# A change to a kernel

A Trainium2 kernel in raw Bass. Each change is traced through the code before it is run; then its result is given, and at the end why.

## The inputs

From the reference program:

~~~python
kernel_name = 'mk_sandwich_d1_jaxref_r8_62fee7'
~~~

The reference program's inputs, by name, type and shape:

~~~text
L0_attn_x: float32 [32, 256, 128]
L0_attn_Wq: float32 [128, 1024]
L0_attn_Wk: float32 [128, 1024]
L0_attn_Wv: float32 [128, 1024]
L0_attn_Wo: float32 [1024, 128]
L0_attn_Wf: float32 [128, 16]
L0_attn_bf: float32 [16]
L0_attn_Wg: float32 [128, 1024]
L0_attn_qnw: float32 [1024]
L0_attn_knw: float32 [1024]
L0_attn_onw: float32 [64]
L0_attn_kconv_w: float32 [1024, 4]
L0_attn_vconv_w: float32 [1024, 4]
L0_ffn_n1_w: float32 [128]
L0_ffn_n2_w: float32 [128]
L0_ffn_wq: float32 [128, 128]
L0_ffn_wk: float32 [128, 128]
L0_ffn_wv: float32 [128, 128]
L0_ffn_wo: float32 [128, 128]
L0_ffn_qn_w: float32 [8]
L0_ffn_kn_w: float32 [8]
L0_ffn_gate_w: float32 [4, 128]
L0_ffn_e0_up: float32 [256, 128]
L0_ffn_e0_down: float32 [128, 256]
L0_ffn_e1_w1: float32 [256, 128]
L0_ffn_e1_w2: float32 [256, 128]
L0_ffn_e1_down: float32 [128, 256]
L0_ffn_e2_l1: float32 [256, 128]
L0_ffn_e2_l2: float32 [256, 256]
L0_ffn_e2_l3: float32 [256, 256]
L0_ffn_e2_l4: float32 [128, 256]
L0_ffn_e3_down: float32 [128, 128]
L0_ffn_e3_up: float32 [256, 128]
L0_ffn_e3_out: float32 [128, 256]
~~~

## The kernel

This version passes the check below. Parts that the changes do not touch are left out, as marked.

~~~python
from contextlib import ExitStack
import numpy as np
import concourse.bass as bass
from concourse import mybir
F32 = mybir.dt.float32
F16 = mybir.dt.float16
I32 = mybir.dt.int32
BF16 = mybir.dt.bfloat16
ALU = mybir.AluOpType
ACT = mybir.ActivationFunctionType
X = mybir.AxisListType.X
P = 128
D = 128
T = 256
TT = T // P
H, DH = 16, 64
C = H * DH
CT = C // P
TAPS = 4
HB, DB = 16, 8
SLOT = 32
NE = 4
HID = 256
MUTE = 32
PAIRS = H // 2
HALF = 512
# ... lines 27 to 35 left out
SERIES = [1.0 / (2 * k + 1) for k in range(8, 0, -1)]
WORK = ([("A", "k00"), ("A", "k01"), ("A", "k10"), ("A", "k11"), ("B", "kpT"), ("B", "qpT")]
        + [("A", n) for n in ("kT0", "qT0", "kT1", "qT1", "kT2", "qT2", "kT3", "qT3")]
        + [("B", "oB0"), ("B", "oB1"), ("B", "aT"), ("E", "down0"), ("E", "down1"), ("B", "wo0"), ("B", "wo1"),
# ... lines 40 to 46 stand in the diff
BLOCKS_AHEAD = {"X": 2, "A": 1, "B": 0, "E": -1}
class Segment:
    def __init__(self, n, offset):
        self.n, self.offset = n, offset
    def of(self, signal, n):
        return self.offset[signal.block] * signal.per + n
    def at(self, block, signal, n):
        return self.offset[block] * signal.per + n
class Signal:
    def __init__(self, sem, block, per):
        self.sem, self.block, self.per = sem, block, per
class Ring:
    def __init__(self, size, uses, segments):
        self.size, self.at, n = size, {}, 0
        self.names = [name for _, name in uses]
        for seg in segments:
# ... lines 63 to 66 left out
    def place(self, seg, name):
        n = self.at[seg.n, name]
        return n % self.size, n // self.size
def build(nc, x_in, w, out):
    NB = x_in.shape[0]
    periods = range(-BLOCKS_AHEAD["X"], NB - BLOCKS_AHEAD["E"])
    segments = [Segment(n, {block: i + ahead for block, ahead in BLOCKS_AHEAD.items() if 0 <= i + ahead < NB})
                for n, i in enumerate(periods)]
    with ExitStack() as ctx:
# ... lines 76 to 81 left out
        def signal(name, block, per):
            return Signal(sem(name), block, per)
        work_banks = [psum(f"work{i}", [P, HALF]) for i in range(2)]
        score_banks = [psum(f"scores{i}", [P, 2, HALF]) for i in range(2)]
# ... lines 86 to 88 left out
        identb = sb("identb", [P, P], BF16)
        mask = sb("mask", [P, P], BF16)
        tri = sb("tri", [P, T])
        before = sb("before", [P, TT, NE, NE])
# ... lines 93 to 106 left out
        up0, up1, up2, l1 = (sb(n, [P, 2, HID], F16) for n in ("e0_upT", "e1_w1T", "e1_w2T", "e2_l1T"))
        l2, l3 = (sb(n, [P, 2, 2, HID], F16) for n in ("e2_l2T", "e2_l3T"))
        e3d = sb("e3_downT", [P, 2, D], F16)
        e3u = sb("e3_upT", [P, 2, HID], F16)
# ... lines 111 to 126 left out
        k_turned = pair(region(3))
        q_turned = [channels(o_sb[:].rearrange("p t h d -> p t (h d)")[:, a, 0:C].bitcast(F16)) for a in range(2)]
# ... lines 129 to 137 left out
        probs = [sb(f"probs{i}", [P, 2, 3 * P]) for i in range(2)]
# ... lines 139 to 141 left out
        k2 = sb("k2", [P, 2, CT, T], F16)
        q2 = sb("q2", [P, 2, CT, T], F16)
# ... lines 144 to 173 left out
        qTb = sb("qTb", [P, 4, 4, T], F16)
# ... lines 175 to 189 left out
        h0, h1 = (hid01[:, 2 * i * T:2 * (i + 1) * T].bitcast(F16).rearrange("p (a c t) -> p a c t", a=2, c=2)
                  for i in range(2))
        outT_b = region(2)[:, 0:1024].rearrange("p (g t) -> p g t", g=4)
        h2a, h2b, h3b = (sb(f"hid{i}", [P, 2, 2, T], F16) for i in range(3))
        h2c = h2a
        h3a = sb("h3a", [P, 2, 1, T], F16)
# ... lines 196 to 223 left out
        q_summed = signal("q_summed", "A", 4)
        k_summed = signal("k_summed", "A", 4)
        qk_scale = signal("qk_scale", "A", 2 + ROOT_STEPS)
# ... lines 227 to 232 stand in the diff
        o_normed = signal("o_normed", "A", TT)
        y_ready = signal("y_ready", "A", TT)
        o_stats = signal("o_stats", "B", 4)
# ... lines 236 to 247 left out
        h1_hi, h1_lo = signal("h1_hi", "B", 1), signal("h1_lo", "B", 1)
# ... lines 249 to 251 left out
        qk_summed = signal("qk_summed", "B", 1)
        b_scale = signal("b_scale", "B", 1 + ROOT_STEPS)
        qk_normed = signal("qk_normed", "B", 1)
# ... lines 255 to 261 stand in the diff
        x2_head = signal("x2_head", "B", 1)
        x2_squared = signal("x2_squared", "B", 1)
        x2_summed = signal("x2_summed", "B", 1)
# ... lines 265 to 283 left out
        score_ring = Ring(2, SCORES, segments)
        probs_ring = Ring(2, ATTENTION, segments)
        scores_ready = [sem(f"scores_ready{i}") for i in range(2)]
        scores_read = [sem(f"scores_read{i}") for i in range(2)]
        probs_used = [sem(f"probs_used{i}") for i in range(2)]
        work_filled = [sem(f"work_filled{i}") for i in range(4)] + scores_ready
        work_freed = [sem(f"work_freed{i}") for i in range(4)] + scores_read
# ... lines 291 to 293 left out
        def place(seg, name):
            ring = ring_of(name)
            slot, before_it = ring.place(seg, name)
            return slot + {id(work): 0, id(spare): 2, id(score_ring): 4}[id(ring)], before_it
# ... lines 298 to 300 left out
        def used(seg, name):
            slot, before_it = place(seg, name)
            return work_freed[slot], before_it + 1
        def wait_used(eng, seg, names):
            latest = {}
            for name in names:
                latest[place(seg, name)[0]] = name
            for name in latest.values():
                eng.wait_ge(*used(seg, name))
# ... lines 310 to 312 left out
        def run(engine, *stages):
            for seg in segments:
                for block, stage in stages:
                    if block in seg.offset:
                        stage(seg)
# ... lines 318 to 327 left out
        at = [0]
# ... lines 329 to 343 left out
        at[0] = max(at[0], 2048)
# ... lines 345 to 368 left out
        def _(sp):
# ... lines 370 to 383 left out
                sp.wait_ge(x1_ready.sem, seg.at("A", x1_ready, 0))
                sp.dma_start(x_keep[:], tokens_of(x_in, b)).then_inc(x_copied.sem, 16)
            def move_cum(seg):
# ... lines 387 to 395 left out
                for i, at_row in enumerate(decay_rows):
                    sp.dma_start(q2[at_row:at_row + 3, i], src[i]).then_inc(decay_loaded.sem, 16)
                    sp.dma_start(k2[at_row + 3:at_row + 6, i], src[i]).then_inc(decay_loaded.sem, 16)
            def stack_unit(seg, name, turned, u, done, nat_of_hi, cross_of_hi, nat_of_lo, cross_of_lo):
# ... lines 400 to 402 left out
                for dst in nat_of_hi:
                    sp.dma_start(dst[lower, 0, cs], turned_hi[lower, cs]).then_inc(done[u].sem, 16)
                    sp.dma_start(dst[upper, 1, cs], turned_hi[upper, cs]).then_inc(done[u].sem, 16)
                for dst in cross_of_hi:
                    sp.dma_start(dst[upper, 0, cs], turned_hi[lower, cs]).then_inc(done[u].sem, 16)
                    sp.dma_start(dst[lower, 1, cs], turned_hi[upper, cs]).then_inc(done[u].sem, 16)
                sp.wait_ge(*used(seg, name))
                for dst in nat_of_lo:
                    sp.dma_start(dst[lower, 0, cs], turned_lo[lower, cs]).then_inc(done[u].sem, 16)
                    sp.dma_start(dst[upper, 1, cs], turned_lo[upper, cs]).then_inc(done[u].sem, 16)
                for dst in cross_of_lo:
                    sp.dma_start(dst[upper, 0, cs], turned_lo[lower, cs]).then_inc(done[u].sem, 16)
                    sp.dma_start(dst[lower, 1, cs], turned_lo[upper, cs]).then_inc(done[u].sem, 16)
            def stack_k(seg, u):
                stack_unit(seg, f"kT{u}", k_turned, u, k_stacked, (k1, k2), (), (), (k1,))
# ... lines 418 to 423 left out
                sp.dma_start(tokens_of(out, b), x1_keep[:]).then_inc(out_stored.sem, 16)
            run(sp, ("X", load_x), ("A", load_residual), ("A", stack), ("E", store), ("X", move_cum))
            sp.wait_ge(out_stored.sem, 16 * NB)
# ... lines 427 to 433 stand in the diff
            def step(ins):
                steps[0] += 1
                ins.then_inc(pool_init, 1)
                pool.wait_ge(pool_init, steps[0])
            step(pool.memset(ident[:], 1.0))
            step(pool.affine_select(out=ident[:], in_=ident[:], compare_op=ALU.is_equal, fill=0.0, base=0,
                                    pattern=[[-1, P]], channel_multiplier=1))
            step(pool.tensor_copy(ident16[:], ident[:]))
            step(pool.tensor_copy(identb[:], ident[:]))
            step(pool.memset(tri[:], 1.0))
            step(pool.affine_select(out=tri[:], in_=tri[:], compare_op=ALU.is_ge, fill=0.0, base=0,
                                    pattern=[[1, T]], channel_multiplier=-1))
            step(pool.memset(mask[:], 0.0))
            step(pool.affine_select(out=mask[:], in_=mask[:], compare_op=ALU.is_ge, fill=MASKED, base=0,
                                    pattern=[[1, P]], channel_multiplier=-1))
            step(pool.memset(before[:], 1.0))
            step(pool.affine_select(out=before[:], in_=before[:], compare_op=ALU.is_gt, fill=0.0, base=0,
                                    pattern=[[0, TT], [1, NE], [-1, NE]], channel_multiplier=0))
# ... lines 452 to 472 left out
            def rsqrt(seg, done, n, dst, src, name, tmp):
                cols = src.shape[-1]
                pool.tensor_tensor(tmp, src, eps[name][:, 0:cols], ALU.add).then_inc(done.sem, 1)
                pool.wait_ge(done.sem, seg.of(done, n))
                pool.tensor_tensor(dst, tmp, mhalf[:, 0:cols], ALU.pow).then_inc(done.sem, 1)
# ... lines 478 to 480 left out
            def square_k(t, half):
                def stage(seg):
                    lo = half * HALF
                    pool.wait_ge(*used(seg, f"k{t}{half}"))
                    pool.tensor_tensor(ksq[:, t, lo:lo + HALF], ks[:, t, lo:lo + HALF], ks[:, t, lo:lo + HALF],
                                       ALU.mult).then_inc(k_squared.sem, 1)
# ... lines 487 to 492 stand in the diff
                if part == 0:
                    pool.wait_ge(q_normed.sem, seg.of(q_normed, 2))
                    pool.wait_ge(*used(seg, "qT3"))
                pool.wait_ge(o_copied.sem, seg.of(o_copied, end))
                num = o_sb[:, :, hh, 0:DH]
                pool.tensor_tensor(osq.rearrange("p t (h d) -> p t h d", d=DH)[:, :, hh, :], num, num, ALU.mult)\
                    .then_inc(o_squared.sem, 1)
            def norm_o(seg):
# ... lines 501 to 527 left out
            def stack_unit(seg, name, turned, u, done, nat_of_hi, cross_of_hi, nat_of_lo, cross_of_lo):
# ... lines 529 to 531 left out
                for dst in nat_of_hi:
                    pool.dma_start(dst[lower, 0, cs], turned_hi[lower, cs]).then_inc(done[u].sem, 16)
                    pool.dma_start(dst[upper, 1, cs], turned_hi[upper, cs]).then_inc(done[u].sem, 16)
                for dst in cross_of_hi:
                    pool.dma_start(dst[upper, 0, cs], turned_hi[lower, cs]).then_inc(done[u].sem, 16)
                    pool.dma_start(dst[lower, 1, cs], turned_hi[upper, cs]).then_inc(done[u].sem, 16)
                pool.wait_ge(*used(seg, name))
                for dst in nat_of_lo:
                    pool.dma_start(dst[lower, 0, cs], turned_lo[lower, cs]).then_inc(done[u].sem, 16)
                    pool.dma_start(dst[upper, 1, cs], turned_lo[upper, cs]).then_inc(done[u].sem, 16)
                for dst in cross_of_lo:
                    pool.dma_start(dst[upper, 0, cs], turned_lo[lower, cs]).then_inc(done[u].sem, 16)
                    pool.dma_start(dst[lower, 1, cs], turned_lo[upper, cs]).then_inc(done[u].sem, 16)
            def stack_q(seg, u):
                stack_unit(seg, f"qT{u}", q_turned, u, q_stacked, (q2,), (q1,), (q1,), ())
            def square_x2(seg):
# ... lines 548 to 552 left out
            def route(seg):
# ... lines 554 to 556 left out
            def rstd_f(seg):
                pool.wait_ge(f_stats.sem, seg.of(f_stats, 4))
                rsqrt(seg, f_rstd, 1, rs_x[:], mv_f[:, :, 1], "ln", t_x[:])
            run(pool, square_k(0, 0), ("B", rstd_o), ("B", rstd_b), square_k(0, 1), square_k(1, 0), ("B", square_b),
# ... lines 561 to 568 stand in the diff
            def filled(seg, name):
                bank, slot, n = work_of(seg, name)
                act.wait_ge(work_filled[slot], n + 1)
                return bank, slot
            def project_q(name):
                def stage(seg):
                    t, lo = int(name[1]), int(name[2]) * HALF
                    bank, slot = filled(seg, name)
                    if name == "q00":
                        act.wait_ge(o_summed.sem, seg.of(o_summed, 0))
                    act.activation(qsq[:, t, lo:lo + HALF], bank[:], ACT.Square).then_inc(q_squared.sem, 1)
                    act.activation(qs[:, t, lo:lo + HALF], bank[:], ACT.Copy).then_inc(work_freed[slot], 1)
                return "A", stage
            def tanh_kg_of(name):
                def stage(seg):
                    n = KG_UNITS.index(name)
                    bank, slot = filled(seg, name)
                    if n >= 2:
                        act.wait_ge(*used(seg, KG_UNITS[n - 2]))
                    else:
                        act.wait_ge(*used(segments[seg.n - 1], V_UNITS[n + 2]))
                    act.activation(tanh_a[:, n % 2, :], bank[:], ACT.Tanh, scale=0.5).then_inc(tanh_kg.sem, 1)
                return "A", stage
            def tanh_of_v(seg, n):
                bank, _ = filled(seg, V_UNITS[n])
                if n >= 2:
                    act.wait_ge(*used(seg, V_UNITS[n - 2]))
# ... lines 596 to 629 left out
                exps(seg, "A", steps)
            def copy_outT_b(seg, half):
                act.wait_ge(*multiplied(seg, f"B{4 * half + 3}"))
                act.activation(outT_b[:, 2 * half:2 * half + 2, :].rearrange("p g t -> p (g t)"), out_banks[half][:],
                               ACT.Copy).then_inc(outT_b_ready.sem, 1)
            def keep(seg):
                act.wait_ge(out_stored.sem, seg.at("B", out_stored, 0))
                act.wait_ge(x1_ready.sem, seg.at("B", x1_ready, 1))
# ... lines 638 to 640 left out
                act.wait_ge(f_norm.sem, seg.at("B", f_norm, 0))
# ... lines 642 to 645 left out
            def copy_qkv(t):
                def stage(seg):
                    bank, slot = filled(seg, f"qkv{t}")
                    if t == 0:
                        act.wait_ge(k_lo.sem, seg.of(k_lo, 0))
                        act.wait_ge(q_lo.sem, seg.of(q_lo, 0))
                    act.activation(qk[:, t].rearrange("p a h d -> p (a h d)"), bank[:, 0:2 * D], ACT.Copy)\
                       .then_inc(qk_copied.sem, 1)
                    act.activation(vb[:, t, :, 0:DB], bank[:, 2 * D:3 * D].rearrange("p (h d) -> p h d", d=DB),
                                   ACT.Copy).then_inc(work_freed[slot], 1)
                return "B", stage
            def fetch_exp(seg):
# ... lines 658 to 660 left out
            def turned_pads(seg, name):
                bank, slot = filled(seg, name)
                return bank[:].bitcast(F16).rearrange("p (j t) -> p j t", j=4), slot
            def copy_first_k(seg):
                kturned, _ = turned_pads(seg, "kpT")
                act.activation(kTb[:, 0], kturned[:, 0], ACT.Copy).then_inc(k_spread.sem, 1)
            def copy_first_q(seg):
                qturned, _ = turned_pads(seg, "qpT")
                for r in range(4):
                    rows = slice(r * SLOT, (r + 1) * SLOT)
                    act.activation(qTb[rows, 0, r, :], qturned[rows, 0], ACT.Copy).then_inc(q_spread.sem, 1)
            def copy_other_pads(seg):
                kturned, kslot = turned_pads(seg, "kpT")
# ... lines 674 to 685 stand in the diff
            def copy_xfT(seg):
                bank, _ = filled(seg, "xfT")
                act.activation(xfT[:, 0], bank[:, 0:T], ACT.Copy).then_inc(xfT_hi.sem, 1)
# ... lines 689 to 695 stand in the diff
                if n >= 2:
                    act.wait_ge(hid_lo.sem, seg.of(hid_lo, LO_PARTS.index(gelus[n - 2]) + 1))
                act.activation(gelu32[n % 2][:, 0:cols], bank[:, 0:cols], ACT.Gelu).then_inc(hid_hi.sem, 1)
                act.activation(dst[:, 0].rearrange("p c t -> p (c t)"), bank[:, 0:cols], ACT.Gelu)\
                   .then_inc(work_freed[slot], 1)
            def tanh_e1(seg):
                bank, slot = filled(seg, "e1a")
                act.wait_ge(qk_summed.sem, seg.of(qk_summed, 1))
                act.activation(tanh_b[:], bank[:], ACT.Tanh, scale=0.5).then_inc(tanh_b_ready.sem, 1)
            def hi_e1(seg):
                act.wait_ge(*used(seg, "e1b"))
                act.activation(h1[:, 0].rearrange("p c t -> p (c t)"), tanh_b[:], ACT.Copy).then_inc(h1_hi.sem, 1)
            def turned_y(seg):
                for n, name in enumerate(("yTa", "yTb")):
                    slot = score_ring.place(seg, name)[0]
                    filled(seg, name)
                    act.activation(yT[0][:, 4 * n:4 * n + 4, :].rearrange("p c t -> p (c t)"),
                                   score_banks[slot][:].rearrange("p i t -> p (i t)"), ACT.Copy).then_inc(hi_a.sem, 1)
            def v_unit(n):
                return "X", lambda s: tanh_of_v(s, n)
            def gelu_of(name, dst):
                return "E", lambda s: gelu(s, name, dst)
            def turn(name, dst, *units):
                return "A", lambda s: turned(s, name, dst, units)
            def attend_b(*pairs):
                return "B", lambda s: exps(s, "B", pairs)
# ... lines 722 to 732 stand in the diff
                attend_a(4), tanh_kg_of("g10"), tanh_kg_of("g11"), attend_a(5), ("X", copy_xT), attend_a(6),
                ("X", gate), ("B", copy_xfT), attend_a(7), ("B", tanh_e1), ("B", route), ("B", hi_e1), ("B", keep),
                v_unit(0), v_unit(1), v_unit(2), v_unit(3), ("A", turned_y), ("B", fetch_gelu))
        @block.vector
        def _(dve):
            dve.wait_ge(s_load, loads_total)
            steps = [0]
            def step(ins):
                steps[0] += 1
                ins.then_inc(dve_init, 1)
# ... lines 743 to 763 left out
            for n, (srcs, scale, dst) in enumerate(groups):
                cols = sum(-(-r // P) * c if r >= P else r for _, r, c, _ in srcs)
# ... lines 766 to 777 left out
            def filled(seg, name):
                bank, slot, n = work_of(seg, name)
                dve.wait_ge(work_filled[slot], n + 1)
                return bank, slot
# ... lines 782 to 802 left out
            def stats_x(seg):
# ... lines 804 to 826 left out
            def gates_log(seg):
# ... lines 828 to 845 left out
            def take_cum(seg):
# ... lines 847 to 864 left out
            def silu(seg, name, th, th_ready, dst):
# ... lines 866 to 870 left out
                dve.scalar_tensor_tensor(out=dst, in0=th, scalar=1.0, in1=src, op0=ALU.add, op1=ALU.mult)\
                   .then_inc(work_freed[slot], 1)
            def silu_kg(name):
                m, t, lo, n = name[0], int(name[1]), int(name[2]) * HALF, KG_UNITS.index(name)
                return "A", lambda s: silu(s, name, tanh_a[:, n % 2, :], (tanh_kg.sem, s.of(tanh_kg, n + 1)),
                                           {"k": ks, "g": gs}[m][:, t, lo:lo + HALF])
            def silu_v(n):
                def stage(seg):
                    t, half = divmod(n, 2)
                    if "A" in seg.offset:
                        dve.wait_ge(*multiplied(seg, f"A{PAIRS - 1}"))
                    silu(seg, V_UNITS[n], tanh_a[:, n % 2, :], (tanh_v.sem, seg.of(tanh_v, n + 1)),
                         vs[:, t, half * 8:half * 8 + 8, 0:DH])
                return "X", stage
            def sum_qk(seg, t, m):
                for half in range(2):
                    lo, hh = half * HALF, slice(half * 8, half * 8 + 8)
                    squared, src, at_row = {"k": (k_squared, ksq, 0), "q": (q_squared, qsq, 1)}[m]
                    dve.wait_ge(squared.sem, seg.of(squared, 2 * t + half + 1))
                    dve.tensor_reduce(ss_qk[:, at_row, t, hh], by_head(src[:, t, lo:lo + HALF]), X, ALU.add)\
                       .then_inc((k_summed, q_summed)[at_row].sem, 1)
            def root_qk(seg):
                for n, (summed, eps_of) in enumerate(((k_summed, 4 * DH * EPS_A), (q_summed, DH * EPS_A))):
                    dve.wait_ge(summed.sem, seg.of(summed, 4))
# ... lines 895 to 900 stand in the diff
                    dve.wait_ge(qk_scale.sem, seg.of(qk_scale, qk_scale.per))
                hh = slice(half * 8, half * 8 + 8)
                for n, (x_t, done) in enumerate(((ks, k_normed), (qs, q_normed))):
                    cols = x_t.rearrange("p t (h d) -> p t h d", d=DH)[:, :, hh, :]
                    r = r_qk[:, n, :, hh].unsqueeze(3).broadcast_to([P, TT, H // 2, DH])
                    dve.tensor_tensor(cols, cols, r, ALU.mult).then_inc(done.sem, 1)
            def split_turned(seg, name, dst, units):
                for u in units:
                    bank, slot = filled(seg, f"{name}{u}")
                    dve.wait_ge(hi_a.sem, seg.of(hi_a, TURNED.index(f"{name}{u}") + 1))
                    if name != "qT":
                        hi, lo = (part[:, 2 * u:2 * u + 2, :].rearrange("p c t -> p (c t)") for part in dst)
                        dve.tensor_tensor(lo, bank[:], hi, ALU.subtract).then_inc(work_freed[slot], 1)
# ... lines 914 to 919 left out
                    last.then_inc(work_freed[slot], 1)
# ... lines 921 to 940 left out
            def gate_o(seg):
# ... lines 942 to 945 left out
            def stats_of_o(seg):
                bank, slot = filled(seg, "attn_out")
                stats(seg, o_stats, lambda t: bank[:, t * D:(t + 1) * D], stats_o, mv_o)
            def layernorm_o(seg):
# ... lines 950 to 958 left out
                dve.wait_ge(x_copied.sem, seg.at("B", x_copied, 16))
                dve.tensor_tensor(x1[:], x_keep[:], x1[:], ALU.add).then_inc(x1_ready.sem, 1)
            def stats_of_b(seg):
# ... lines 962 to 967 left out
            def layernorm_b(seg):
                dve.wait_ge(b_rstd.sem, seg.at("B", b_rstd, 1))
# ... lines 970 to 972 left out
            def first_norm(seg):
# ... lines 974 to 977 left out
            def split_hT(seg):
# ... lines 979 to 981 left out
            def root_b(seg):
# ... lines 983 to 989 left out
            def pads(seg):
# ... lines 991 to 1014 left out
                    dve.wait_ge(f_norm.sem, seg.at("B", f_norm, 0))
# ... lines 1016 to 1029 left out
            def route(seg):
# ... lines 1031 to 1036 left out
            def route_weights(seg):
                dve.wait_ge(route_exp.sem, seg.at("E", route_exp, 1))
                dve.tensor_reduce(es[:], ex[:], X, ALU.add).then_inc(route_dve.sem, 1)
                dve.wait_ge(route_dve.sem, seg.at("E", route_dve, 1))
                dve.reciprocal(er[:], es[:]).then_inc(route_dve.sem, 1)
                dve.wait_ge(route_dve.sem, seg.at("E", route_dve, 2))
                dve.tensor_tensor(pr[:], ex[:], er[:].unsqueeze(2).broadcast_to([P, TT, NE]), ALU.mult)\
                   .then_inc(route_dve.sem, 1)
                dve.wait_ge(route_dve.sem, seg.at("E", route_dve, 3))
# ... lines 1046 to 1049 left out
                dve.wait_ge(route_cmp.sem, seg.at("E", route_cmp, 2))
                dve.tensor_tensor(ge[:], ge[:], before[:], ALU.mult).then_inc(route_cmp.sem, 1)
                dve.wait_ge(route_cmp.sem, seg.at("E", route_cmp, 3))
                dve.tensor_tensor(cnt[:], gt[:], ge[:], ALU.add).then_inc(route_cmp.sem, 1)
                dve.wait_ge(route_cmp.sem, seg.at("E", route_cmp, 4))
                dve.tensor_reduce(rank[:], cnt[:], X, ALU.add).then_inc(route_dve.sem, 1)
                dve.wait_ge(route_dve.sem, seg.at("E", route_dve, 4))
                dve.scalar_tensor_tensor(out=top[:], in0=rank[:], scalar=1.5, in1=pr[:], op0=ALU.is_lt,
                                         op1=ALU.mult).then_inc(route_sel.sem, 1)
                dve.wait_ge(route_sel.sem, seg.at("E", route_sel, 1))
                dve.tensor_reduce(tsum[:], top[:], X, ALU.add).then_inc(route_dve.sem, 1)
                dve.wait_ge(route_dve.sem, seg.at("E", route_dve, 5))
                dve.tensor_scalar(trec[:], tsum[:], 1e-8, None, ALU.add).then_inc(route_recip.sem, 1)
                dve.wait_ge(route_recip.sem, seg.at("E", route_recip, 1))
                dve.reciprocal(tsum[:], trec[:]).then_inc(route_recip.sem, 1)
                dve.wait_ge(route_recip.sem, seg.at("E", route_recip, 2))
                dve.tensor_tensor(wts[:], top[:], tsum[:].unsqueeze(2).broadcast_to([P, TT, NE]), ALU.mult)\
                   .then_inc(wts_ready.sem, 1)
            def lo_part(seg, dst, src, hi_ready):
                cols = dst.shape[2] * T
# ... lines 1070 to 1076 stand in the diff
                bank, slot = filled(seg, "e1a")
                dve.wait_ge(tanh_b_ready.sem, seg.of(tanh_b_ready, 1))
                dve.scalar_tensor_tensor(out=tanh_b[:], in0=tanh_b[:], scalar=1.0, in1=bank[:], op0=ALU.add,
                                         op1=ALU.mult).then_inc(work_freed[slot], 1)
                bank, slot = filled(seg, "e1b")
# ... lines 1082 to 1089 stand in the diff
                for n, name in enumerate(("yTa", "yTb")):
                    slot = score_ring.place(seg, name)[0]
                    dve.wait_ge(hi_a.sem, seg.of(hi_a, TURNED.index(name) + 1))
                    hi, lo = (part[:, 4 * n:4 * n + 4, :].rearrange("p c t -> p (c t)") for part in yT)
                    dve.tensor_tensor(lo, score_banks[slot][:].rearrange("p i t -> p (i t)"), hi, ALU.subtract)\
                       .then_inc(scores_read[slot], 1)
            def mix(seg, experts):
                if experts[0] == 0:
                    dve.wait_ge(wts_ready.sem, seg.at("E", wts_ready, 1))
                banks = [(filled(seg, f"down{t}") if experts[0] == 0 else work_of(seg, f"down{t}"))
                         for t in range(TT)]
                for e in experts:
                    for t in range(TT):
# ... lines 1103 to 1106 left out
                        dve.scalar_tensor_tensor(out=acc, in0=bank[:, e * P:e * P + D - MUTE],
                                                 scalar=wts[:, t, e:e + 1], in1=acc, op0=ALU.mult,
                                                 op1=ALU.add)\
                           .then_inc(mixed.sem if e < NE - 1 else work_freed[slot], 1)
# ... lines 1111 to 1113 left out
            def finish(seg):
# ... lines 1115 to 1120 left out
                dve.wait_ge(x1_copied.sem, seg.at("E", x1_copied, 1))
                dve.tensor_tensor(x1_keep[:], ex_out[:], x1_keep[:], ALU.add).then_inc(out_ready.sem, 1)
            def turn(name, dst, *units):
# ... lines 1124 to 1145 stand in the diff
            pe.wait_ge(s_load, loads_total)
            pe.wait_ge(s_const, 1)
            for n, (srcs, _, _) in enumerate(groups):
# ... lines 1149 to 1151 left out
                for _, rows, cols, src in srcs:
                    for c in range(cols // P):
                        for r in range(-(-rows // P)):
                            m = min(P, rows)
# ... lines 1156 to 1161 left out
            def take(seg, name):
# ... lines 1163 to 1167 left out
                pe.wait_ge(work_freed[slot], n)
                return bank, work_filled[slot]
            def turn(seg, name, src):
                bank, full = take(seg, name)
                for t in range(TT):
                    last = pe.transpose(bank[:, t * P:(t + 1) * P], src[:, t], ident[:])
                last.then_inc(full, 1)
# ... lines 1175 to 1213 left out
            def cumulate(seg):
# ... lines 1215 to 1227 left out
            def turn_k(seg, units):
                pe.wait_ge(k_normed.sem, seg.of(k_normed, units[-1] // 2 + 1))
                turn_heads(seg, "kT", ks, units)
            def turn_q(seg, units):
                pe.wait_ge(q_normed.sem, seg.of(q_normed, units[-1] // 2 + 1))
                turn_heads(seg, "qT", qs, units)
            BLOCKS = ((slice(0, T), 0, slice(0, T)), (slice(T, T + P), 1, slice(P, T)))
            def scores_a(seg, p):
                slot, n = score_ring.place(seg, f"A{p}")
                pe.wait_ge(scores_read[slot], n)
                rows = (slice(0, DH + 6), slice(0, P))
                for i in range(2):
                    for cols, s, toks in BLOCKS:
# ... lines 1241 to 1253 stand in the diff
                for i in range(2):
                    keys, pr = [vs[:, s, 2 * p + i, :] for s in range(TT)], probs[slot][:, i]
                    pe.matmul(bank[:, 0, i, :], pr[:, 0:P], keys[0], start=True, stop=True)
                    pe.matmul(bank[:, 1, i, :], pr[:, P:T], keys[0], start=True, stop=False)
                    last = pe.matmul(bank[:, 1, i, :], pr[:, T:T + P], keys[1], start=False, stop=True)
                last.then_inc(probs_used[slot], 1)
            def attention_a(seg, steps):
                if steps[0] == 0:
                    pe.wait_ge(decay_loaded.sem, seg.at("A", decay_loaded, 64))
                for p in steps:
                    if p < PAIRS:
# ... lines 1265 to 1273 left out
            def turn_y(seg):
# ... lines 1275 to 1297 left out
            def qkv_b(t):
                def stage(seg):
                    bank, full = take(seg, f"qkv{t}")
                    pe.wait_ge(*used(seg, "hT"))
                    for a, b in PARTS:
                        last = pe.matmul(bank[:, 0:3 * D], hT[:, a, t * P:(t + 1) * P], wqkv[:, b],
                                         start=(a, b) == PARTS[0], stop=(a, b) == PARTS[-1])
                    last.then_inc(full, 1)
                return "B", stage
            def turn_pads(seg):
# ... lines 1308 to 1317 left out
            def scores_b(seg, p):
                slot, n = score_ring.place(seg, f"B{p}")
                pe.wait_ge(scores_read[slot], n)
                j, r = divmod(2 * p, 4)
                first, second = (score_banks[slot][:, s] for s in range(2))
                two = qTb[:, j, r:r + 2, :]
                pe.matmul(first.rearrange("p (i t) -> p i t", i=2), kTb[:, j, 0:P], two, start=True, stop=False)
                pe.matmul(first.rearrange("p (i t) -> p i t", i=2)[:, :, 0:P], identb[:],
                          mask[:].unsqueeze(1).broadcast_to([P, 2, P]), start=False, stop=True)
                pe.matmul(second[:, 0:T].rearrange("p (i t) -> p i t", i=2), kTb[:, j, P:T], two[:, :, P:T],
                          start=True, stop=False)
                pe.matmul(second[:, 0:T].rearrange("p (i t) -> p i t", i=2), identb[:],
                          mask[:].unsqueeze(1).broadcast_to([P, 2, P]), start=False, stop=True)\
                  .then_inc(scores_ready[slot], 1)
# ... lines 1332 to 1339 stand in the diff
                for s in range(TT):
                    for i in range(2):
                        head = 2 * p + i
                        g, j = divmod(head, 4)
                        dst = out_banks[g // 2][j * SLOT:(j + 1) * SLOT, (g % 2) * T + s * P:(g % 2 + 1) * T]
# ... lines 1345 to 1355 left out
            def attention_b(seg, steps):
                for p in steps:
                    if p == 0:
                        pe.wait_ge(k_spread.sem, seg.of(k_spread, 1))
                        pe.wait_ge(q_spread.sem, seg.of(q_spread, 2))
                    if p == 1:
                        pe.wait_ge(q_spread.sem, seg.of(q_spread, 4))
                    if p == 2:
# ... lines 1364 to 1369 stand in the diff
                    if p >= 1:
                        values_b(seg, p - 1)
            def turn_out(seg):
                wait_used(pe, seg, ["oB0", "oB1"])
                turn(seg, "aT", ao[:].rearrange("p t h d -> p t (h d)"))
            def output_b(seg):
                for t in range(TT):
                    bank, full = take(seg, f"wo{t}")
                    pe.wait_ge(*used(seg, "aT"))
                    pe.matmul(bank[:, 0:D - MUTE], aT[:, t * P:(t + 1) * P], wo_b[:, MUTE:], start=True, stop=True)\
                      .then_inc(full, 1)
            def layer(seg, name, weights, inputs, cols=HID):
# ... lines 1382 to 1392 left out
            def wait_lo(seg, name):
                pe.wait_ge(hid_lo.sem, seg.of(hid_lo, LO_PARTS.index(name) + 1))
# ... lines 1395 to 1397 left out
            def route(seg):
# ... lines 1399 to 1405 left out
            def on_x(name, weights, cols=HID):
                return "E", lambda s: layer(s, name, flat_pair(weights), flat_pair(xfT), cols)
            def gate_of_x(name, weights):
                return "B", lambda s: layer(s, name, flat_pair(weights), flat_pair(xfT))
            def deeper(name, weights, before_it, inputs):
                def stage(seg):
                    wait_lo(seg, before_it)
                    layer(seg, name, tiled_pair(weights) if len(weights.shape) == 4 else flat_pair(weights),
                          tiled_pair(inputs))
                return "E", stage
            def experts_down(seg):
                steps = [(k, a, b) for k in range(2) for a, b in PARTS]
                for t in range(TT):
                    bank, full = take(seg, f"down{t}")
                    for e, name, hid in ((0, "e0", h0), (3, "e3b", h3b), (2, "e2c", h2c), (1, "e1", h1)):
                        if name == "e1":
                            pe.wait_ge(h1_lo.sem, seg.at("E", h1_lo, 1))
# ... lines 1423 to 1429 left out
            def k_unit(*units):
                return "A", lambda s: turn_k(s, units)
            def q_unit(*units):
                return "A", lambda s: turn_q(s, units)
            def attend_a(*steps):
                return "A", lambda s: attention_a(s, steps)
            def attend_b(*steps):
                return "B", lambda s: attention_b(s, steps)
            def project_a(*names):
                return "A", lambda s: project(s, names)
            def project_v(n):
                def stage(seg):
                    if "A" in seg.offset and V_UNITS[n] in spare.names:
                        pe.wait_ge(o_copied.sem, seg.of(o_copied, PAIRS))
                    project(seg, [V_UNITS[n]])
                return "X", stage
            def taps_of(name, first, end):
# ... lines 1447 to 1462 stand in the diff
def kernel(**inputs):
    import numpy as _np
    import concourse.bacc as _bacc
# ... lines 1466 to 1480 left out
~~~

## The check

Each version is built for the chip and then run in the instruction-level simulator with its race detector on. The run must end, and the outputs must be finite and agree with the reference within bounds. A version can fail by a data race, a semaphore race, a deadlock, NaN or inf, wrong values, a read of memory that it has not written, or a refusal by the build. The simulator fills memory that was never written with NaN and refuses most reads of bytes that still belong to an earlier tile. The race detector takes semaphore waits and drains, with what follows from them, as order. Queue order serves between TensorE's matmuls and transposes, except in the row-tile case below; on another engine it does not order a compute instruction's write after an earlier compute instruction's read, whatever the distance. It also counts as data races, when nothing orders them, two engines on one PSUM bank and 32-partition quadrant, reads included; two matmuls from different row tiles of one tiling mode into one bank and quadrant; and two Pool instructions in which different Q7 cores both read or both write the same 16 partitions, the cores being counted from each operand's start partition. A wait on an engine's compute instruction covers its earlier compute instructions. Most reads of SBUF or PSUM bytes last written under another tensor's name are refused, padding included.

## Change 1, to the kernel above

~~~diff
--- before.py
+++ after.py
@@ -40,7 +40,7 @@
            ("A", "g00"), ("A", "g01"), ("A", "g10"), ("A", "g11"), ("X", "xT"), ("X", "gate_logits"), ("B", "xfT"),
            ("B", "route"), ("B", "e1a"), ("B", "e1b"), ("X", "v00"), ("X", "v01"), ("X", "cum")])
 SPARE = [("A", "q00"), ("B", "attn_out"), ("E", "e2a"), ("B", "hT"), ("A", "q01"), ("B", "qkv0"), ("B", "qkv1"),
-         ("E", "e3a"), ("A", "q10"), ("E", "e0"), ("A", "q11"), ("E", "e2b"), ("X", "v10"), ("X", "v11")]
+         ("E", "e3a"), ("E", "e2b"), ("A", "q10"), ("E", "e0"), ("A", "q11"), ("X", "v10"), ("X", "v11")]
 ATTENTION = [("B", f"B{p}") for p in range(PAIRS)] + [("A", f"A{p}") for p in range(PAIRS)]
 SCORES = [("E", "e3b"), ("E", "e2c")] + ATTENTION + [("A", "yTa"), ("A", "yTb")]
 TURNED = ["kT0", "qT0", "kT1", "qT1", "kT2", "qT2", "kT3", "qT3", "yTa", "yTb"]
@@ -227,6 +227,7 @@
         k_normed = signal("k_normed", "A", 2)
         q_normed = signal("q_normed", "A", 2)
         o_copied = signal("o_copied", "A", PAIRS)
+        causal = signal("causal", "A", PAIRS)
         o_squared = signal("o_squared", "A", 3)
         o_summed = signal("o_summed", "A", 3)
         o_scale = signal("o_scale", "A", 2 + ROOT_STEPS)
@@ -255,7 +256,8 @@
         q_weighted = signal("q_weighted", "B", 1)
         k_hi, k_lo = signal("k_hi", "B", 2), signal("k_lo", "B", 1)
         q_hi, q_lo = signal("q_hi", "B", 2), signal("q_lo", "B", 1)
-        q_spread = signal("q_spread", "B", 7)
+        q_spread = signal("q_spread", "B", 6)
+        q_spread_dve = signal("q_spread_dve", "B", 1)
         k_spread = signal("k_spread", "B", 1)
         outT_b_ready = signal("outT_b_ready", "B", 2)
         den_ready = signal("den_ready", "B", TT)
@@ -427,7 +429,7 @@
         O_PARTS = [(0, 4), (4, 6), (6, 8)]
         KG_UNITS = ["k00", "k01", "k10", "k11", "g00", "g01", "g10", "g11"]
         V_UNITS = ["v00", "v01", "v10", "v11"]
-        LO_PARTS = ("e2a", "e3a", "e0", "e2b", "e3b", "e2c")
+        LO_PARTS = ("e2a", "e3a", "e2b", "e0", "e3b", "e2c")
         @block.gpsimd
         def _(pool):
             steps = [0]
@@ -487,6 +489,17 @@
                 return "A", stage
             def heads(ap):
                 return ap.rearrange("p t (h d) -> p (t h) d", d=DH)
+            def cut(*pairs):
+                def stage(seg):
+                    for p in pairs:
+                        slot, n = score_ring.place(seg, f"A{p}")
+                        pool.wait_ge(scores_read[slot], n + 1)
+                        ahead = probs[slot][:].rearrange("p i (b t) -> p i b t", b=3)
+                        for b in (0, 2):
+                            ins = pool.affine_select(out=ahead[:, :, b, :], in_=ahead[:, :, b, :], compare_op=ALU.is_ge,
+                                                     fill=0.0, base=0, pattern=[[0, 2], [1, P]], channel_multiplier=-1)
+                        ins.then_inc(causal.sem, 1)
+                return "A", stage
             def square_o(seg, part):
                 first, end = O_PARTS[part]
                 hh = slice(2 * first, 2 * end)
@@ -561,8 +574,8 @@
                 ("B", weight_q), ("B", norm_b), square_k(1, 1),
                 ("X", rstd_a), ("A", lambda s: stack_q(s, 0)),
                 ("A", lambda s: stack_q(s, 1)), ("A", lambda s: stack_q(s, 2)), ("A", lambda s: stack_q(s, 3)),
-                ("E", rstd_f), ("B", square_x2), ("A", lambda s: square_o(s, 0)),
-                ("A", lambda s: square_o(s, 1)), ("B", route), ("A", lambda s: square_o(s, 2)), ("A", norm_o))
+                cut(0, 1), ("E", rstd_f), cut(2), ("B", square_x2), cut(3, 4), ("A", lambda s: square_o(s, 0)), cut(5, 6),
+                ("A", lambda s: square_o(s, 1)), ("B", route), cut(7), ("A", lambda s: square_o(s, 2)), ("A", norm_o))
         @block.scalar
         def _(act):
             act.wait_ge(s_init, 1)
@@ -674,12 +687,9 @@
                 act.activation(kTb[:, 1:4].rearrange("p j t -> p (j t)"), kturned[:, 1:4].rearrange("p j t -> p (j t)"),
                                ACT.Copy).then_inc(work_freed[kslot], 1)
                 qturned, qslot = turned_pads(seg, "qpT")
-                for r in range(4):
+                for r in range(2):
                     rows = slice(r * SLOT, (r + 1) * SLOT)
-                    last = act.activation(qTb[rows, 1:4, r, :], qturned[rows, 1:4], ACT.Copy)
-                    if r < 3:
-                        last.then_inc(q_spread.sem, 1)
-                last.then_inc(work_freed[qslot], 1)
+                    act.activation(qTb[rows, 1:4, r, :], qturned[rows, 1:4], ACT.Copy).then_inc(q_spread.sem, 1)
             def copy_aT(seg):
                 bank, slot = filled(seg, "aT")
                 act.activation(aT[:], bank[:, 0:T], ACT.Copy).then_inc(work_freed[slot], 1)
@@ -689,7 +699,7 @@
             def route(seg):
                 act.wait_ge(route_shift.sem, seg.of(route_shift, 1))
                 act.activation(ex[:], ls[:], ACT.Exp).then_inc(route_exp.sem, 1)
-            gelus = ("e2a", "e3a", "e0", "e2b", "e3b", "e2c")
+            gelus = ("e2a", "e3a", "e2b", "e0", "e3b", "e2c")
             def gelu(seg, name, dst):
                 n, cols = gelus.index(name), dst.shape[2] * T
                 bank, slot = filled(seg, name)
@@ -722,11 +732,12 @@
             def attend_a(*steps):
                 return "A", lambda s: attention_a(s, steps)
             run(act, project_q("q00"), tanh_kg_of("k00"), tanh_kg_of("k01"), gelu_of("e2a", h2a), ("B", copy_hT),
-                tanh_kg_of("k10"), project_q("q01"), copy_qkv(0), copy_qkv(1), gelu_of("e3a", h3a), tanh_kg_of("k11"),
-                project_q("q10"), gelu_of("e0", h0), project_q("q11"), gelu_of("e2b", h2b), gelu_of("e3b", h3b),
-                ("B", copy_first_k), ("B", copy_first_q), gelu_of("e2c", h2c), ("B", fetch_exp),
-                attend_b(0, 1), ("B", copy_other_pads), attend_b(2), turn("kT", k_turned, 0), attend_b(3), turn("qT", q_turned, 0), attend_b(4),
-                turn("kT", k_turned, 1), attend_b(5), ("B", lambda s: copy_outT_b(s, 0)), turn("qT", q_turned, 1),
+                tanh_kg_of("k10"), project_q("q01"), copy_qkv(0), copy_qkv(1), gelu_of("e3a", h3a), gelu_of("e2b", h2b),
+                tanh_kg_of("k11"), project_q("q10"), gelu_of("e0", h0), project_q("q11"), gelu_of("e3b", h3b),
+                gelu_of("e2c", h2c), ("B", copy_first_k), ("B", copy_first_q), ("B", fetch_exp),
+                attend_b(0, 1), ("B", copy_other_pads), turn("kT", k_turned, 0), attend_b(2), turn("qT", q_turned, 0),
+                attend_b(3), turn("kT", k_turned, 1), attend_b(4), turn("qT", q_turned, 1), attend_b(5),
+                ("B", lambda s: copy_outT_b(s, 0)),
                 turn("kT", k_turned, 2), attend_b(6), turn("qT", q_turned, 2), turn("kT", k_turned, 3), attend_b(7),
                 turn("qT", q_turned, 3), ("B", lambda s: copy_outT_b(s, 1)),
                 attend_a(0, 1), ("B", copy_aT), attend_a(2, 3), ("B", keep_head), tanh_kg_of("g00"), tanh_kg_of("g01"),
@@ -895,6 +906,14 @@
                     dve.tensor_scalar(v_qk[:, n], ss_qk[:, n], eps_of, None, ALU.add).then_inc(qk_scale.sem, 1)
                 flat = [ap[:].rearrange("p a t h -> p (a t h)") for ap in (r_qk, v_qk, a_qk, y_qk)]
                 root(seg, qk_scale, 2, *flat)
+            def copy_other_q(seg):
+                bank, slot = filled(seg, "qpT")
+                qturned = bank[:].bitcast(F16).rearrange("p (j t) -> p j t", j=4)
+                for r, done in ((2, q_spread_dve.sem), (3, work_freed[slot])):
+                    rows = slice(r * SLOT, (r + 1) * SLOT)
+                    if r == 3:
+                        dve.wait_ge(q_spread.sem, seg.of(q_spread, 6))
+                    dve.tensor_copy(qTb[rows, 1:4, r, :], qturned[rows, 1:4]).then_inc(done, 1)
             def scale_qk(seg, half):
                 if half == 0:
                     wait_used(dve, seg, ["q10", "q11"])
@@ -1070,7 +1089,7 @@
                 dve.wait_ge(*hi_ready)
                 dve.tensor_tensor(dst[:, 1].rearrange("p c t -> p (c t)"), src[:, 0:cols],
                                   dst[:, 0].rearrange("p c t -> p (c t)"), ALU.subtract).then_inc(hid_lo.sem, 1)
-            gelus = ("e2a", "e3a", "e0", "e2b", "e3b", "e2c")
+            gelus = ("e2a", "e3a", "e2b", "e0", "e3b", "e2c")
             def gelu_lo(name, dst):
                 return "E", lambda s: lo_part(s, dst, gelu32[gelus.index(name) % 2], used(s, name))
             def swiglu(seg):
@@ -1082,8 +1101,8 @@
                 dve.wait_ge(*used(seg, "e1a"))
                 dve.tensor_tensor(tanh_b[:], tanh_b[:], bank[:], ALU.mult).then_inc(work_freed[slot], 1)
             def swiglu_lo(seg):
-                dve.wait_ge(*used(seg, "e1b"))
-                dve.wait_ge(h1_hi.sem, seg.of(h1_hi, 1))
+                dve.wait_ge(*used(segments[seg.n - 1], "e1b"))
+                dve.wait_ge(h1_hi.sem, seg.at("E", h1_hi, 1))
                 dve.tensor_tensor(h1[:, 1].rearrange("p c t -> p (c t)"), tanh_b[:],
                                   h1[:, 0].rearrange("p c t -> p (c t)"), ALU.subtract).then_inc(h1_lo.sem, 1)
             def split_y(seg):
@@ -1124,22 +1143,22 @@
                 return "A", lambda s: split_turned(s, name, dst, units)
             def copy(*pairs):
                 return "A", lambda s: copy_o(s, pairs)
-            run(dve, silu_kg("k00"), ("B", stats_of_o), ("B", layernorm_o), ("B", stats_of_b), silu_kg("k01"),
-                ("B", layernorm_b), gelu_lo("e2a", h2a), ("B", split_hT), silu_kg("k10"),
-                ("A", lambda s: sum_qk(s, 0, "k")), ("B", root_b), gelu_lo("e3a", h3a), silu_kg("k11"), ("B", pads),
-                gelu_lo("e0", h0), gelu_lo("e2b", h2b), ("A", lambda s: sum_qk(s, 0, "q")),
+            run(dve, silu_kg("k00"), ("E", swiglu_lo), ("B", stats_of_o), ("B", layernorm_o), ("B", stats_of_b),
+                ("B", layernorm_b), silu_kg("k01"), ("B", split_hT), silu_kg("k10"), gelu_lo("e2a", h2a),
+                ("A", lambda s: sum_qk(s, 0, "k")), ("B", root_b), gelu_lo("e3a", h3a), gelu_lo("e2b", h2b),
+                silu_kg("k11"), ("B", pads), gelu_lo("e0", h0), ("A", lambda s: sum_qk(s, 0, "q")),
                 ("A", lambda s: sum_qk(s, 1, "k")), ("A", lambda s: sum_qk(s, 1, "q")), ("A", root_qk),
-                ("A", lambda s: scale_qk(s, 0)), turn("kT", k_turned, 0), ("A", lambda s: scale_qk(s, 1)),
-                turn("qT", q_turned, 0), ("B", first_norm),
-                gelu_lo("e3b", h3b), turn("kT", k_turned, 1), turn("qT", q_turned, 1), ("X", stats_x),
-                gelu_lo("e2c", h2c), turn("kT", k_turned, 2), turn("qT", q_turned, 2),
+                ("A", lambda s: scale_qk(s, 0)), ("B", copy_other_q), ("X", stats_x), turn("kT", k_turned, 0),
+                ("A", lambda s: scale_qk(s, 1)), turn("qT", q_turned, 0), ("B", first_norm), gelu_lo("e3b", h3b),
+                turn("kT", k_turned, 1), gelu_lo("e2c", h2c), turn("qT", q_turned, 1),
+                turn("kT", k_turned, 2), turn("qT", q_turned, 2),
                 ("X", layernorm_x), turn("kT", k_turned, 3), turn("qT", q_turned, 3), ("E", route_weights),
                 ("B", outputs_b), ("E", lambda s: mix(s, (0, 1, 2, 3))), copy(0),
                 ("E", stats_of_out), copy(1), ("E", finish), ("B", residual_b), silu_kg("g00"), silu_kg("g01"), copy(2),
                 ("B", normalize_b), silu_kg("g10"), silu_kg("g11"), copy(3), copy(4), ("X", split_xT), copy(5),
                 ("X", gates), ("B", split_xfT), ("A", lambda s: sum_o(s, 0)), copy(6), ("B", route), ("B", swiglu),
                 ("A", lambda s: sum_o(s, 1)), copy(7), ("A", lambda s: sum_o(s, 2)), ("A", root_o), silu_v(0),
-                silu_v(1), ("X", gates_log), ("A", gate_o), silu_v(2), silu_v(3), ("B", swiglu_lo), ("X", take_cum),
+                silu_v(1), ("A", gate_o), silu_v(2), ("X", gates_log), silu_v(3), ("X", take_cum),
                 ("A", split_y), ("X", split_cum))
         @block.tensor
         def _(pe):
@@ -1241,13 +1260,11 @@
                         dst = score_banks[slot][:, i, cols]
                         keys = slice(s * P, (s + 1) * P)
                         pe.matmul(dst, k1[:, i, p, keys], q1[:, i, p, toks], start=True, stop=False)
-                        pe.matmul(dst, k2[rows[i], i, p, keys], q2[rows[i], i, p, toks], start=False, stop=False)
-                        last = pe.matmul(score_banks[slot][:, i, cols.start:cols.start + P], identb[:], mask[:],
-                                         start=False, stop=True)
+                        last = pe.matmul(dst, k2[rows[i], i, p, keys], q2[rows[i], i, p, toks], start=False, stop=True)
                 return last.then_inc(scores_ready[slot], 1)
             def values_a(seg, p):
                 slot, n = score_ring.place(seg, f"A{p}")
-                pe.wait_ge(scores_read[slot], n + 1)
+                pe.wait_ge(causal.sem, seg.of(causal, p + 1))
                 if p > 1:
                     pe.wait_ge(o_copied.sem, seg.of(o_copied, p - 1))
                 bank = out_banks[p % 2][:, 0:4 * (DH + 1)].rearrange("p (t h d) -> p t h d", t=TT, h=2)
@@ -1332,8 +1349,8 @@
             def values_b(seg, p):
                 slot, n = score_ring.place(seg, f"B{p}")
                 if p == 0:
-                    wait_used(pe, seg, ["e0", "q11", "e2b"] if "E" in seg.offset and "A" in seg.offset
-                              else ["e0", "e2b"] if "E" in seg.offset else ["q10", "q11"])
+                    wait_used(pe, seg, ["e0", "q11"] if "E" in seg.offset and "A" in seg.offset
+                              else ["e2b", "e0"] if "E" in seg.offset else ["q10", "q11"])
                     pe.wait_ge(o_copied.sem, seg.at("B", o_copied, PAIRS))
                 pe.wait_ge(scores_read[slot], n + 1)
                 flat = probs[slot][:].rearrange("p i t -> p (i t)")
@@ -1364,6 +1381,7 @@
                         pe.wait_ge(*used(seg, "kpT"))
                         pe.wait_ge(q_spread.sem, seg.of(q_spread, 6))
                     if p == 3:
+                        pe.wait_ge(q_spread_dve.sem, seg.of(q_spread_dve, 1))
                         pe.wait_ge(*used(seg, "qpT"))
                     if p < PAIRS:
                         scores_b(seg, p)
@@ -1447,16 +1465,15 @@
                 return "A", lambda s: project_taps(s, name, first, end)
             run(pe, project_a("q00", "k00"), ("B", output_a), project_a("k01"), on_x("e2a", l1), project_a("k10"),
                 ("B", turn_h), project_a("q01"), taps_of("k11", 0, 1), qkv_b(0), qkv_b(1), on_x("e3a", e3d, P),
-                taps_of("k11", 1, 4), project_a("q10"), on_x("e0", up0), project_a("q11"),
-                deeper("e2b", l2, "e2a", h2a), deeper("e3b", e3u, "e3a", h3a), ("B", turn_pads),
-                deeper("e2c", l3, "e2b", h2b),
-                attend_b(0, 1, 2), k_unit(0), attend_b(3), q_unit(0), attend_b(4), k_unit(1), attend_b(5), q_unit(1),
+                deeper("e2b", l2, "e2a", h2a), taps_of("k11", 1, 4), project_a("q10"), on_x("e0", up0),
+                project_a("q11"), deeper("e3b", e3u, "e3a", h3a), deeper("e2c", l3, "e2b", h2b), ("B", turn_pads),
+                attend_b(0, 1), k_unit(0), attend_b(2), q_unit(0), attend_b(3), k_unit(1), attend_b(4), q_unit(1), attend_b(5),
                 k_unit(2), attend_b(6), q_unit(2), k_unit(3), attend_b(7), q_unit(3), attend_b(8),
                 attend_a(0), ("B", turn_values_b), attend_a(1), ("B", turn_out), ("E", experts_down), attend_a(2),
                 ("B", output_b), attend_a(3), project_a("g00", "g01"), attend_a(4), project_a("g10", "g11"),
                 attend_a(5), ("X", turn_x), attend_a(6), ("X", gate_logits), ("B", turn_xf), attend_a(7), ("B", route),
                 gate_of_x("e1a", up1), gate_of_x("e1b", up2), attend_a(8), project_v(0), project_v(1), project_v(2),
-                project_v(3), ("X", cumulate), ("A", turn_y))
+                project_v(3), ("A", turn_y), ("X", cumulate))
 _NAMES = ["x", "Wq", "Wk", "Wv", "Wo", "Wf", "bf", "Wg", "qnw", "knw", "onw", "kconv_w", "vconv_w"]
 _FFN = ["n1_w", "n2_w", "wq", "wk", "wv", "wo", "qn_w", "kn_w", "gate_w", "e0_up", "e0_down", "e1_w1", "e1_w2",
         "e1_down", "e2_l1", "e2_l2", "e2_l3", "e2_l4", "e3_down", "e3_up", "e3_out"]
~~~

### Trace

1. Hunks in order.
- SPARE: e2b moves from after q11 to after e3a. This changes the slots of the two spare PSUM banks.
- New semaphore `causal` (A, 8 per block).
- `q_spread` drops from 7 to 6 and `q_spread_dve` is added (B, 1 per block).
- LO_PARTS and both `gelus` tuples: e2b comes before e0.
- Pool gains `cut`, two affine_selects per pair on `probs`, and its schedule takes cut(0,1) to cut(7).
- ACT `copy_other_pads` copies q rows r=0,1 only and no longer frees qpT.
- ACT schedule reordered.
- DVE gains `copy_other_q` for r=2,3 from the qpT bank; r=3 frees the bank.
- `swiglu_lo` moves to block E of the next segment.
- DVE schedule reordered.
- `scores_a` drops the mask matmul; `values_a` waits on `causal`.
- `values_b` waits on a new name list.
- `attention_b` at p=3 waits on `q_spread_dve`.
- PE schedule: e2b early, pads after e2c, `turn_y` before `cumulate`.

2. Spare ring. In a full segment the order is q00 0, attn_out 1, e2a 0, hT 1, q01 0, qkv0 1, qkv1 0, e3a 1, e2b 0, q10 1, e0 0, q11 1, v10 0, v11 1. PE issues q00, attn_out, e2a, hT, q01, qkv0, qkv1, e3a, e2b, q10, e0, q11, v10, v11, which is the same order. Does `values_b` cover both banks? e0 (0) and q11 (1) are the last uses of each slot before attention. With E and no A, the tail is e2b, e0: adjacent, so both slots. Without E it is q10, q11, adjacent too. Covered.

3. Gelu order. `hid_lo` counts e2a 1, e3a 2, e2b 3, e0 4, e3b 5, e2c 6, and the DVE list runs gelu_lo in that order. Scratch `gelu32[n % 2]` gives e2a 0, e3a 1, e2b 0, e0 1, e3b 0, e2c 1. ACT e2b waits for 1, e0 for 2, e3b for 3 and e2c for 4, each one being the previous reader of its scratch. PE e2b waits for 1, e3b for 2, e2c for 3. h2c is h2a: the ACT write for e2c follows the PE fill of e2c, which lies behind the e2b matmuls on the in-order TensorE. That holds.

4. `cut`. The view is probs[slot] as [P, 2, 3, P]. Block 0 is keys 0..127 against tokens 0..127, block 1 is the same keys against tokens 128..255, block 2 is keys 128..255 against tokens 128..255. Blocks 0 and 2 are the diagonal ones; pattern [1, P] with multiplier -1 and `is_ge` keeps t - key >= 0, the same triangle the removed mask kept. The operand is SBUF, legal for Pool. The two selects write disjoint bytes, and each core stays on its own 16 partitions. `pool.wait_ge(scores_read[slot], n + 1)` puts them after the exp, and `causal` >= p+1 puts the values matmuls after both, since a wait on a compute instruction covers the earlier compute instructions of its engine. `stop=True` moved onto the k2/q2 matmul, so the group still closes.

5. Can the cuts deadlock? cut(0,1) needs exps A0 and A1. PE issues scores A1 before values 0, so both exist. `rstd_f` needs stats_of_out, which follows copy(0) and values 0, and cut 0 is ahead of it. cut(3,4) comes after square_x2, and scores A4 needs the g00/g01 gates, which follow `finish` and hence `rstd_f`, already ahead. cut(7) sits behind Pool `route`; DVE's route is before copy(7), so on the printed order it does not need cut 7. Parts of Pool `route` are left out. No cycle is visible.

6. `swiglu_lo`. It waits `used(segments[seg.n - 1], "e1b")` and `seg.at("E", h1_hi, 1)`. The E offset is i-1, the block that B handled one segment earlier, so the counts match. PE waits `seg.at("E", h1_lo, 1)`. ACT's `tanh_e1` write of tanh_b waits for `qk_summed`, whose DVE producer `root_b` appears to follow swiglu_lo in the list. The body of `root_b` is left out.

7. qTb values. p=2 is j=1, r=0: index rows 0 and 1, written by ACT, and `q_spread` reaches 4+2 = 6. p=3 is j=1, r=2: rows 2 and 3, written by DVE, covered by `q_spread_dve` 1 and `used(seg, "qpT")`. The data reach the matmul in time. qT0 needs slot 1 of the work ring, freed by the DVE r=3 copy, which is ahead of DVE's `turn("kT", k_turned, 0)`. That adds no cycle.

8. The qpT bank now has two reading engines. Are they kept apart by bank and quadrant?
- ACT `copy_first_q`: `for r in range(4)` reads `qturned[rows, 0]`, so quadrants 0, 1, 2, 3 of the bank, incrementing `q_spread` to 1..4.
- ACT `copy_other_pads`: r=0, 1, quadrants 0 and 1, raising it to 5 and 6.
- DVE `copy_other_q`, r=2: reads `qturned[64:96, 1:4]`, quadrant 2 of that same bank, after only `filled(seg, "qpT")`.
- DVE r=3: reads quadrant 3 after `dve.wait_ge(q_spread.sem, seg.of(q_spread, 6))`.
The r=3 read is ordered behind all six ACT reads. Against ACT's later r=0,1 copies the r=2 read is in another quadrant, which is allowed. Against ACT's own first-pad read at r=2 it is in the same quadrant, and the wait on 6 comes only afterwards.

9. Could something earlier on DVE order that r=2 read? Just before it is scale_qk(0), which waits for `used` of q10 and q11 and for `qk_scale`. ACT's last contribution there is q11. On ACT, q11 precedes e3b, e2c, copy_first_k and copy_first_q, so waiting for it says nothing about copy_first_q. `gelu_lo("e0")` is earlier still; e3b and e2c lo parts come later on DVE. The sums wait for q_squared, which precedes the pads' reads on ACT, and for k_squared, which Pool raises without having waited for those reads. `filled` waits for PE's transposes, on which ACT waits too, so it orders neither reader against the other. In the reverse direction, ACT copy_first_q waits for nothing from copy_other_q. Among the unseen waits are the left-out lines in `root`; for `root_qk` their signal is `qk_scale`.

10. The Trainium skill's PSUM page says two different engines in one bank and 32-partition quadrant collide, ScalarE reads against VectorE reads included, even at disjoint columns. Different columns (0 against 1:4) therefore give no shelter, and the check counts such pairs as data races.

11. Remaining places. `turn_y` before `cumulate` uses score banks against a work bank, and DVE take_cum still precedes split_y without PE needing split_y for cum. kT0 needs kpT freed; ACT copy_other_pads is behind attend_b(0, 1), whose scores PE issues before k_unit(0). Both close.

12. Weighing. Ring slots, counts and the causal cut appear sound. The one fault found is the DVE r=2 read of qpT, unordered with ACT's copy_first_q r=2 in one bank and quadrant. It arises in every segment with block B, with no deadlock seen ahead of it. The forecast is a data race; the residual doubt is an ordering hidden in left-out lines.

Verdict before the run: it fails with a data race (chance of passing: 17 in 100).

### Result

The version failed with a data race.

~~~text
PsumBankConflict: PSUM bank conflict (core 0): DVE READ(work1) and the earlier Activation READ(work1) both use PSUM bank 1, partitions 64-95, and nothing orders them: the earlier instruction is Activation instruction #71 and engine DVE is only synchronized with Activation instructions through #67.
Prior Instruction I-5265 : ACT Activation out=[dt.float16@qTb_set+262656:[[4096, 32], [1, 256]]] in=[dt.float16@work1_set+65536:[[1024, 32], [1, 256]], 0, 1, 0] func=ActivationFunctionType.Copy  update:S[q_spread]++1
Current Instruction I-11804 : DVE TensorCopy wait:S[work_filled1]>=16 out=[dt.float16@qTb_set+263680:[[4096, 32], [1024, 3], [1, 256]]] in=[dt.float16@work1_set+65792:[[1024, 32], [1, 768]]]  update:S[q_spread_dve]++1
~~~

## Trying a fix

Step 8 found this. Activation instruction #71 is `copy_first_q` at r=2 reading partitions 64-95 of `work1`; the DVE TensorCopy is `copy_other_q` at r=2, waiting only on `work_filled1`. DVE is synchronized through #67 only. It needs `q_spread` count 4 before its first read of the bank.

~~~diff
--- before.py
+++ after.py
@@ -910,4 +910,5 @@
                 bank, slot = filled(seg, "qpT")
                 qturned = bank[:].bitcast(F16).rearrange("p (j t) -> p j t", j=4)
+                dve.wait_ge(q_spread.sem, seg.of(q_spread, 4))
                 for r, done in ((2, q_spread_dve.sem), (3, work_freed[slot])):
                     rows = slice(r * SLOT, (r + 1) * SLOT)
~~~

Count 4 puts all four first-pad reads before either DVE copy; the later ACT copies at r=0 and r=1 use other quadrants. Increments 5 and 6 follow the counted ones on ACT, so the count is safe. The r=3 copy already waits for 6 before any other DVE work, so no new cycle arises. A second fault in the reordered schedule or in the causal cut could still show. Chance of passing: 82 in 100.

The patched version passed the check.

The patched version passed, so the missing order was the fault; it was not run on a chip. The patch cures it. The cause says "It needs `q_spread` count 4", but the r=2 copy in `copy_first_q` already raises it to 3, so 3 would do. Count 4 gives up the overlap of VectorE's r=2 copy with ScalarE's r=3 first-pad copy. Moving the existing wait for 6 before the loop would give up more.

## Why change 1 failed

The Trainium skill's PSUM page gives the deciding rule: two engines on one PSUM bank and 32-partition quadrant conflict, reads included. Before the change ScalarE made all the q-pad copies itself, so one queue read the bank.

A chip would be exposed too: the page reports `PSUM_COLLISION` and wrong data when ScalarE and VectorE reads overlap in time, and nothing in the failing version prevents that overlap.

The trace in hindsight. The verdict was right, and steps 8, 9 and 10 decide it. Step 6 rested on a guess: `root_b` as producer of `qk_summed` stands in left-out lines. Step 5 left parts of Pool `route` open, and step 9 the lines of `root`. The message settles that last doubt, since it reports no order between the two reads. The patched version keeps the same cuts, slot order, gelu order and `swiglu_lo` placement, so the check found no fault there.

To carry over. When part of a PSUM bank's evacuation moves to a second engine, compare its reads, quadrant by quadrant, with every read the first engine still makes of that bank, the ones outside the edited function included. A wait on the bank's fill does not order two readers, and different columns do not separate them.
